# Two-layer transformer with attention, gated, expert-mixture and quantized feed-forward parts

A Trainium2 kernel in raw Bass, and a series of changes to it. Each change is traced through the code, then its result is given.

The kernel runs its layer parts one after another, each part a block in which the engines it uses, out of sync, pool, tensor, scalar and vector, have their own instruction streams. Within a part, `steps` walks the 16 batch entries (8 pairs in the last part) as a software pipeline: a few opening steps are unrolled with integer t, the middle runs in a `Fori` loop with t as a loop expression, and the tail is unrolled again. Many scratch tiles have two slots chosen by the parity of t, and matmul results pass through eight PSUM banks. Counting semaphores order the hand-overs, within the steps mostly through `ge` with counts derived from t, and `ge` emits nothing for integer counts of zero or less. Many weights of the later parts arrive by DMA in named groups that `load.start` issues and `load.wait` awaits.

## The inputs

The reference program's inputs, by name, type and shape:

~~~text
x: float32 [16, 128, 128]
fside_BxSxS_0: float32 [16, 128, 128]
itok_B_0_5: int32 [16]
itok_B_0_2: int32 [16]
itok_B_0_7: int32 [16]
L0_cond_braak_embed: float32 [6, 128]
L0_attn_Wq: float32 [128, 128]
L0_attn_Wk: float32 [128, 128]
L0_attn_Wv: float32 [128, 128]
L0_attn_Wo: float32 [128, 128]
L0_cond2_Wi0: float32 [5, 128, 512]
L0_cond2_Wi1: float32 [5, 128, 512]
L0_cond2_Wo: float32 [5, 512, 128]
L0_cond2_sWi0: float32 [128, 512]
L0_cond2_sWi1: float32 [128, 512]
L0_cond2_sWo: float32 [512, 128]
L0_cond2_g0: float32 [256, 128]
L0_cond2_g1: float32 [128, 2]
L0_ffn_Wg: float32 [128, 8]
L0_ffn_bg: float32 [8]
L0_ffn_We: float32 [8, 128, 128]
L0_ffn_be: float32 [8, 128]
L1_cond_W1: float32 [128, 32]
L1_cond_b1: float32 [32]
L1_cond_v: float32 [32]
L1_attn_Wq: float32 [128, 128]
L1_attn_Wk: float32 [128, 128]
L1_attn_Wv: float32 [128, 256]
L1_attn_Wg: float32 [128, 256]
L1_attn_Wo: float32 [256, 128]
L1_attn_gn_weight: float32 [64]
L1_cond2_weight: float32 [8, 128, 128]
L1_cond2_bias: float32 [8, 128]
L1_ffn_w1: float32 [512, 128]
L1_ffn_b1: float32 [512]
L1_ffn_w2: float32 [128, 512]
L1_ffn_b2: float32 [128]
~~~

## The kernel

This version passes the check below. Parts that the changes do not touch are left out, as marked.

~~~python
from contextlib import ExitStack
import concourse.bass as bass
from concourse import mybir
F32 = mybir.dt.float32
BF16 = mybir.dt.bfloat16
F16 = mybir.dt.float16
FP8 = mybir.dt.float8e4
I32 = mybir.dt.int32
ALU = mybir.AluOpType
ACT = mybir.ActivationFunctionType
AX = mybir.AxisListType.X
P = 128
B = 16
NEG = -1.0e30
H0, DH0 = 16, 8
HQ = 4
QUARTERS = H0 // HQ
E0, FF = 5, 512
FC = FF // P
NE = 8
A1 = 32
H1, DV1 = 4, 64
VD = H1 * DV1
PAIR = 2
PAIRS = B // PAIR
def ge(eng, sem, count):
    if isinstance(count, int) and count <= 0:
        return
    eng.wait_ge(sem, count)
def apart(eng, passed):
    eng.sem_inc(passed, 1)
def row(t):
    return slice(t, t + 1) if isinstance(t, int) else bass.ds(t, 1)
def steps(eng, lag, step, ahead=0, count=B):
    head = (max(lag, 2) + 3) // 2 * 2
    last = (count - ahead) // 2 * 2
    for t in range(head):
        step(t, t % 2, t // 2)
    with eng.Fori(head // 2, last // 2) as k:
        step(2 * k, 0, k)
        step(2 * k + 1, 1, k)
    for t in range(last, count + lag):
        step(t, t % 2, t // 2)
def live(t, lag, count=B):
    return not isinstance(t, int) or 0 <= t - lag < count
def layer0_attention(nc, D, on, mask_loads):
    sb, sem, bank, xx, ident, idx, load = on.sb, on.sem, on.bank, on.xx, on.ident, on.idx, on.load
    emb = sb("emb", [P, 6, P])
    kt = sb("kt", [P, B, P])
    vs = sb("vs", [P, 2, P])
    wqk = sb("wqk", [P, 4, P])
    wv = sb("wv", [P, P])
    wo = sb("wo", [P, P])
    rope0 = sb("rope0", [P, 4, P])
    own = sb("own", [P, HQ])
    identb = sb("identb", [P, P], BF16)
    causalf = sb("causalf", [P, P])
    causal = sb("causal", [P, HQ, P], BF16)
    qts = sb("qts", [P, 2, P])
    nmc = sb("nmc", [P, 2])
    pc = sb("pc", [P, 2, P])
    sumc = sb("sumc", [P, 2])
    rc = sb("rc", [P, 2])
    pn = sb("pn", [P, 2, P])
    pts = sb("pts", [P, 2, P])
    yts = sb("yts", [P, 2, P])
    rtmp = sb("rtmp", [P, 4, P])
    qkr = sb("qkr", [P, 2, 2, P])
    kbd = sb("kbd", [P, 2, HQ, P])
    vz = sb("vz", [P, 2, H0, 32])
    nmh = sb("nmh", [P, 2, HQ])
    ph = sb("ph", [P, 2, HQ, P])
    pth = sb("pth", [P, 2, HQ, P])
    sumh = sb("sumh", [P, 2, H0])
    rh = sb("rh", [P, H0, DH0])
    rhs_ = sb("rhs", [P, H0])
    rbt = sb("rbt", [P, P])
    aot = sb("aot", [P, P])
    s_idx, s_ident, s_x, s_emb, s_wqk, s_wvo, s_rope0, s_small0 = (sem(n) for n in (
        "s_idx", "s_ident", "s_x", "s_emb", "s_wqk", "s_wvo", "s_rope0", "s_small0"))
    s_in = [sem("s_in_first"), sem("s_in_rest")]
    s_vs = [sem("s_vs0"), sem("s_vs1")]
    (a_bf, a_zero, a_qt, a_s, a_max, a_exp, a_rec, a_pn, a_ptp, a_pt, a_ytp, a_yt, a_qk, a_vp, a_v, a_rt, a_rope, a_kbd,
     a_hs, a_hm, a_he, a_ht, a_hev_d, a_hev_a, a_pv, a_rs, a_rh, a_rbp, a_rb, a_aot, a_ow, a_x) = (sem(n) for n in (
         "a_bf", "a_zero", "a_qt", "a_s", "a_max", "a_exp", "a_rec", "a_pn", "a_ptp", "a_pt", "a_ytp", "a_yt", "a_qk",
         "a_vp", "a_v", "a_rt", "a_rope", "a_kbd", "a_hs", "a_hm", "a_he", "a_ht", "a_hev_d", "a_hev_a", "a_pv", "a_rs",
         "a_rh", "a_rbp", "a_rb", "a_aot", "a_ow", "a_x"))
    FIRST = 4
    with nc.Block() as block:
        @block.sync
        def _(sp):
            sp.dma_start(idx[:, :, :], D["idx"]).then_inc(s_idx, 16)
            sp.dma_start(emb[:, :, :], D["emb"]).then_inc(s_emb, 16)
            sp.dma_start(xx[:, 1, 0:FIRST], D["xt"][:, 0:FIRST]).then_inc(s_in[0], 16)
            sp.dma_start(kt[:, 0:FIRST], D["kt"][:, 0:FIRST]).then_inc(s_in[0], 16)
            def step(t, p, k):
                ge(sp, a_ytp, t - 1)
                sp.dma_start(vs[:, p, :], D["v"][row(t)].rearrange("o t d -> (o t) d")).then_inc(s_vs[p], 16)
                if isinstance(t, int) and t == 1:
                    sp.dma_start(xx[:, 1, FIRST:B], D["xt"][:, FIRST:B]).then_inc(s_in[1], 16)
                    sp.dma_start(kt[:, FIRST:B], D["kt"][:, FIRST:B]).then_inc(s_in[1], 16)
                    sp.dma_start(xx[:, 0], D["x"]).then_inc(s_x, 16)
                if isinstance(t, int) and t == 3:
                    load.start(sp, "gated")
            steps(sp, 0, step)
            for group in ("mixture", "pooling", "retention", "quantized"):
                load.start(sp, group)
            sp.wait_ge(s_idx, 16)
            mask_loads(sp)
        @block.gpsimd
        def _(pool):
            pool.memset(vz[:, :, :, :], 0.0).then_inc(a_zero, 1)
            pool.wait_ge(s_idx, 16)
            pool.wait_ge(s_emb, 16)
            pool.wait_ge(s_small0, 32)
            pool.wait_ge(s_in[0], 32)
            def step(t, p, k):
                if isinstance(t, int) and t == 3:
                    pool.wait_ge(s_in[1], 32)
                if live(t, -1):
                    c, q = t + 1, 1 - p
                    stage = pool.value_load(idx[0:1, 0, row(c)], min_val=0, max_val=5)
                    ge(pool, a_s, c - 1)
                    apart(pool, on.passed_pool)
                    pool.tensor_tensor(qts[:, q, :], xx[:, 1, row(c), :].rearrange("p o s -> p (o s)"),
                                       emb[:, bass.ds(stage, 1), :].rearrange("p o s -> p (o s)"),
                                       ALU.add).then_inc(a_qt, 1)
                if live(t, 0):
                    ge(pool, a_rope, t + 1)
                    ge(pool, a_hs, 4 * (t - 1))
                    apart(pool, on.passed_pool)
                    for j in range(HQ):
                        ins = pool.tensor_scalar(kbd[:, p, j, :], qkr[:, p, 1, :], own[:, j:j + 1], 1.0, ALU.mult, ALU.mult)
                    ins.then_inc(a_kbd, 1)
            step(-1, 1, -1)
            steps(pool, 0, step, ahead=1)
        @block.tensor
        def _(pe):
            pe.wait_ge(s_in[0], 32)
            pe.wait_ge(s_ident, 16)
            pe.wait_ge(s_wqk, 16)
            pe.wait_ge(s_wvo, 32)
            pe.wait_ge(a_bf, 2)
            def scores(h, q, g):
                n = 4 * h + g
                b = bank[3 + g % 2]
                ge(pe, a_he, n - 1)
                if g == 0:
                    ge(pe, a_kbd, h + 1)
                pe.matmul(b, qkr[32 * g:32 * g + 32, q, 0, :], kbd[32 * g:32 * g + 32, q, :, :],
                          start=True, stop=False)
                pe.matmul(b, identb[:, :], causal[:, :, :], start=False, stop=True).then_inc(a_hs, 1)
            def turn(h, g):
                n = 4 * h + g
                b = bank[5 + g % 2]
                ge(pe, a_he, n + 1)
                ge(pe, a_hev_d if g % 2 == 0 else a_hev_a, 2 * h + g // 2)
                for j in range(HQ):
                    ins = pe.transpose(b[:, j * P:(j + 1) * P], ph[:, g % 2, j, :], ident[:, :])
                ins.then_inc(a_ht, 1)
            def weigh(h, q, g):
                ge(pe, a_hev_d if g % 2 == 0 else a_hev_a, 2 * h + g // 2 + 1)
                if g == 0:
                    ge(pe, a_v, h + 1)
                    ge(pe, a_aot, h)
                for j in range(HQ):
                    ins = pe.matmul(bank[7][32 * g:32 * g + 32, 0:P], vz[:, q, HQ * g + j, :], pth[:, g % 2, j, :],
                                    start=(j == 0), stop=(j == HQ - 1), tile_position=(0, 32 * g))
                ins.then_inc(a_pv, 1)
            def step(t, p, k):
                c, h, o = t, t - 1, t - 2
                q = 1 - p
                if isinstance(t, int) and t == 3:
                    pe.wait_ge(s_in[1], 32)
                if live(t, 1):
                    scores(h, q, 0)
                if live(t, 2):
                    turn(o, 3)
                    ge(pe, a_rh, o + 1)
                    ge(pe, a_x, o)
                    pe.transpose(bank[1][:, 0:P], rh[:, :, :].rearrange("p h d -> p (h d)"), ident[:, :]).then_inc(a_rbp, 1)
                    weigh(o, p, 2)
                if live(t, 0):
                    ge(pe, a_pt, c + 1)
                    ge(pe, s_vs[p], 16 * (k + 1))
                    pe.matmul(bank[0][:, 0:P], vs[:, p, :], pts[:, p, :], start=True, stop=True).then_inc(a_ytp, 1)
                if live(t, 1):
                    scores(h, q, 1)
                    turn(h, 0)
                if live(t, 2):
                    weigh(o, p, 3)
                if live(t, 0):
                    ge(pe, a_yt, c + 1)
                    ge(pe, a_rt, c)
                    for j in range(4):
                        ins = pe.matmul(bank[2][:, j * P:(j + 1) * P], wqk[:, j, :], yts[:, p, :], start=True, stop=True)
                    ins.then_inc(a_qk, 1)
                    pe.matmul(bank[0][:, 0:P], yts[:, p, :], wv[:, :], start=True, stop=True).then_inc(a_vp, 1)
                if live(t, 1):
                    scores(h, q, 2)
                    turn(h, 1)
                    weigh(h, q, 0)
                if live(t, -1):
                    ge(pe, a_qt, c + 2)
                    ge(pe, a_v, c + 1)
                    pe.matmul(bank[0][:, 0:P], qts[:, q, :], kt[:, row(c + 1), :], start=True, stop=True).then_inc(a_s, 1)
                if live(t, 1):
                    scores(h, q, 3)
                if live(t, 2):
                    ge(pe, a_aot, o + 1)
                    pe.matmul(bank[1][:, 0:P], aot[:, :], wo[:, :], start=True, stop=True)
                    pe.matmul(bank[1][:, P:2 * P], wo[:, :], aot[:, :], start=True, stop=True).then_inc(a_ow, 1)
                if live(t, 1):
                    turn(h, 2)
                    weigh(h, q, 1)
                if live(t, -1):
                    ge(pe, a_pn, c + 2)
                    pe.transpose(bank[0][:, 0:P], pn[:, q, :], ident[:, :]).then_inc(a_ptp, 1)
            step(-1, 1, -1)
            steps(pe, 2, step, ahead=1)
        @block.scalar
        def _(act):
            act.dma_start(ident[:, :], D["ident"]).then_inc(s_ident, 16)
            act.dma_start(wqk[:, :, :], D["wqk"]).then_inc(s_wqk, 16)
            act.dma_start(wv[:, :], D["wv"]).then_inc(s_wvo, 16)
            act.dma_start(wo[:, :], D["wo"]).then_inc(s_wvo, 16)
            act.dma_start(causalf[:, :], D["causal"]).then_inc(s_small0, 16)
            act.dma_start(own[:, :], D["own"]).then_inc(s_small0, 16)
            act.dma_start(rope0[:, :, :], D["rope0"]).then_inc(s_rope0, 16)
            act.wait_ge(a_zero, 1)
            def exps(h, q, g):
                ge(act, a_hm, 4 * h + g + 1)
                ge(act, a_ht, 4 * h + g - 1)
                if g == 0:
                    ge(act, a_rs, h - 1)
                for j in range(HQ):
                    ins = act.activation(ph[:, g % 2, j, :], bank[3 + g % 2][:, j * P:(j + 1) * P], ACT.Exp,
                                         bias=nmh[:, g % 2, j:j + 1], accum_out=sumh[:, q, HQ * g + j:HQ * g + j + 1])
                ins.then_inc(a_he, 1)
            def turned(h, g):
                ge(act, a_ht, 4 * h + g + 1)
                ge(act, a_pv, 4 * h + g - 1)
                act.activation(pth[:, g % 2, :, :], bank[5 + g % 2], ACT.Copy).then_inc(a_hev_a, 1)
            act.preload_act_table(ACT.Exp)
            def step(t, p, k):
                c, h, o = t, t - 1, t - 2
                q = 1 - p
                if live(t, 2):
                    turned(o, 3)
                if live(t, 1):
                    exps(h, q, 0)
                if live(t, 0):
                    ge(act, a_ytp, c + 1)
                    ge(act, a_vp, c - 1)
                    act.activation(yts[:, p, :], bank[0][:, 0:P], ACT.Copy).then_inc(a_yt, 1)
                if live(t, 2):
                    ge(act, a_rbp, o + 1)
                    ge(act, a_aot, o)
                    act.activation(rbt[:, :], bank[1][:, 0:P], ACT.Copy).then_inc(a_rb, 1)
                if live(t, 1):
                    exps(h, q, 1)
                if live(t, 0):
                    ge(act, a_vp, c + 1)
                    ge(act, a_pv, 4 * (c - 1))
                    for j in range(HQ):
                        ins = act.activation(vz[:, p, j:H0:HQ, DH0 * j:DH0 * (j + 1)],
                                             bank[0][:, 0:P].rearrange("p (g j d) -> p g j d", g=4, j=HQ)[:, :, j, :],
                                             ACT.Copy)
                    ins.then_inc(a_v, 1)
                if live(t, 1):
                    turned(h, 1)
                    exps(h, q, 2)
                if live(t, -1):
                    ge(act, a_max, c + 2)
                    ge(act, a_pn, c)
                    act.activation(pc[:, q, :], bank[0][:, 0:P], ACT.Exp, bias=nmc[:, q:q + 1],
                                   accum_out=sumc[:, q:q + 1]).then_inc(a_exp, 1)
                if live(t, 1):
                    exps(h, q, 3)
                if live(t, -1):
                    ge(act, a_ptp, c + 2)
                    ge(act, a_ytp, c)
                    act.activation(pts[:, q, :], bank[0][:, 0:P], ACT.Copy).then_inc(a_pt, 1)
            step(-1, 1, -1)
            steps(act, 2, step, ahead=1)
        @block.vector
        def _(dve):
            dve.wait_ge(s_ident, 16)
            dve.tensor_copy(identb[:, :], ident[:, :]).then_inc(a_bf, 1)
            dve.wait_ge(s_small0, 32)
            dve.tensor_copy(causal[:, :, :], causalf[:, :].unsqueeze(1).to_broadcast([P, HQ, P])).then_inc(a_bf, 1)
            dve.wait_ge(s_rope0, 16)
            def maxima(h, g):
                ge(dve, a_hs, 4 * h + g + 1)
                ge(dve, a_he, 4 * h + g - 1)
                dve.tensor_reduce(nmh[:, g % 2, :], bank[3 + g % 2].rearrange("p (h k) -> p h k", h=HQ), AX, ALU.max,
                                  negate=True).then_inc(a_hm, 1)
            def turned(h, g):
# ... lines 299 to 301 left out
            def step(t, p, k):
# ... lines 303 to 330 left out
                if live(t, -1):
                    ge(dve, a_s, c + 2)
                    ge(dve, a_exp, c)
                    dve.tensor_reduce(nmc[:, q:q + 1], bank[0][:, 0:P], AX, ALU.max, negate=True).then_inc(a_max, 1)
                if live(t, 1):
                    maxima(h, 3)
# ... lines 337 to 344 left out
                if live(t, 2):
                    if isinstance(t, int) and t == 2:
                        dve.wait_ge(s_x, 16)
                    ge(dve, a_ow, o + 1)
# ... lines 349 to 353 left out
def layer0_gated_ffn(nc, D, on):
# ... lines 355 to 376 left out
    with nc.Block() as block:
        @block.sync
        def _(sp):
            def step(t, p, k):
                ge(sp, b_dn[0], t - 1)
                e = sp.value_load(idx[0:1, 1, row(t)], min_val=0, max_val=E0 - 1)
                sp.dma_start(ewi[:, p, 0, :], D["ewi0"][bass.ds(e, 1)].rearrange("o d f -> (o d) f")).then_inc(s_ew[p], 16)
                sp.dma_start(ewi[:, p, 1, :], D["ewi1"][bass.ds(e, 1)].rearrange("o d f -> (o d) f")).then_inc(s_ew[p], 16)
                sp.dma_start(ewo[:, p, :, :], D["ewo"][bass.ds(e, 1)].rearrange("o p c d -> (o p) c d")).then_inc(s_ew[p], 16)
            steps(sp, 0, step)
        @block.tensor
        def _(pe):
# ... lines 389 to 402 left out
            def step(t, p, k):
                if live(t, 0):
                    up(t, 1, load["swi"])
                if live(t, 1):
                    ge(pe, b_est, t - 2)
                    down(t - 1, 1 - p, 0, ewo[:, 1 - p])
                if live(t, 0):
                    ge(pe, s_ew[p], 48 * (k + 1))
                    up(t, 0, ewi[:, p])
                if live(t, 1):
                    down(t - 1, 1 - p, 1, load["swo"])
            steps(pe, 1, step)
            pe.wait_ge(b_est, B)
            pe.matmul(bank[6][:, 0:B], load["g0"][:, 0, :], est[:, 0, :, 0], start=True, stop=False)
            pe.matmul(bank[6][:, 0:B], load["g0"][:, 1, :], est[:, 1, :, 0], start=False, stop=True).then_inc(b_g, 1)
            pe.wait_ge(b_relu, 1)
            pe.matmul(bank[7][:, 0:B], load["g1"][:, 0, :], hgate[:, :], start=True, stop=True)
            pe.matmul(bank[7][:, B:2 * B], load["g1"][:, 1, :], hgate[:, :], start=True, stop=True).then_inc(b_l, 1)
        @block.scalar
        def _(act):
            act.preload_act_table(ACT.Gelu_apprx_tanh)
            def step(t, p, k):
                for w, lag in ((1, 0), (0, 0)):
                    if live(t, lag):
                        ge(act, b_up[w], t + 1)
                        ge(act, b_hid[w], t)
                        act.activation(gel[:, w, :], bank[2 * w], ACT.Gelu_apprx_tanh).then_inc(b_gel[w], 1)
                    if w == 1 and live(t, 2):
                        o = t - 2
                        ge(act, b_dn[0], o + 1)
                        ge(act, b_dn[1], o + 1)
                        act.activation(est[:, :, row(o), :], bank[4 + p][:, 0:2 * P].rearrange("p (w s) -> p w s", w=2),
                                       ACT.Copy).then_inc(b_est, 1)
            steps(act, 2, step)
            act.preload_act_table(ACT.Exp)
            act.wait_ge(b_d, 1)
            act.activation(eg[:, :, :], dg[:, :, :], ACT.Exp).then_inc(b_e, 1)
            act.wait_ge(b_w, 1)
            for b in range(B):
                act.activation(est1[:, b, :], est[:, 1, b, :], ACT.Copy, scale=wg[:, 1, b:b + 1]).then_inc(b_sh, 1)
        @block.vector
        def _(dve):
            def step(t, p, k):
                for w in (1, 0):
                    ge(dve, b_gel[w], t + 1)
                    ge(dve, b_dn[w], t - 1)
                    dve.tensor_tensor(hid[:, p, w, :], gel[:, w, :], bank[2 * w + 1], ALU.mult).then_inc(b_hid[w], 1)
            steps(dve, 0, step)
            dve.wait_ge(b_g, 1)
            dve.tensor_scalar(hgate[:, :], bank[6][:, 0:B], 0.0, None, ALU.max).then_inc(b_relu, 1)
            dve.wait_ge(b_l, 1)
            dve.tensor_copy(lg[:, :, :], bank[7][:, 0:2 * B].rearrange("p (w b) -> p w b", w=2)).then_inc(b_lc, 1)
            dve.wait_ge(b_lc, 1)
            dve.tensor_tensor(mg[:, :], lg[:, 0, :], lg[:, 1, :], ALU.max).then_inc(b_m, 1)
            dve.wait_ge(b_m, 1)
            dve.tensor_tensor(dg[:, :, :], lg[:, :, :], mg[:, :].unsqueeze(1).to_broadcast([P, 2, B]),
                              ALU.subtract).then_inc(b_d, 1)
            dve.wait_ge(b_e, 1)
            dve.tensor_tensor(sg[:, :], eg[:, 0, :], eg[:, 1, :], ALU.add).then_inc(b_s, 1)
            dve.wait_ge(b_s, 1)
            dve.reciprocal(rg[:, :], sg[:, :]).then_inc(b_r, 1)
            dve.wait_ge(b_r, 1)
            dve.tensor_tensor(wg[:, :, :], eg[:, :, :], rg[:, :].unsqueeze(1).to_broadcast([P, 2, B]),
                              ALU.mult).then_inc(b_w, 1)
            dve.wait_ge(b_w, 1)
            for b in range(B):
                dve.wait_ge(b_sh, b + 1)
                dve.scalar_tensor_tensor(on.c2t[:, b, :], est[:, 0, b, :], wg[:, 0, b:b + 1], est1[:, b, :],
                                         ALU.mult, ALU.add).then_inc(b_c, 1)
    on.b_c = b_c
def layer0_mixture(nc, D, on):
    sb, sem, bank, xx, ident, load = on.sb, on.sem, on.bank, on.xx, on.ident, on.load
    L = sb("L", [P, B, NE])
# ... lines 476 to 493 left out
    gs = sb("gs", [P, B, NE])
    c2s = sb("c2s", [P, 2, P])
    yw = sb("yw", [P, 2, NE, P])
    ys = sb("ys", [P, 2, P])
    xs = sb("xs", [P, 2, P])
    res1 = sb("res1", [3, NE * P])
    res2 = sb("res2", [3, NE * P])
    be1 = sb("be1", [3, NE * P], BF16)
    be2 = sb("be2", [3, NE * P], BF16)
    be3 = sb("be3", [3, NE * P], BF16)
    bsel = sb("bsel", [3, NE * P])
    bsel2 = sb("bsel2", [3, NE * P])
    beb = sb("beb", [3, NE * P], BF16)
    ones3 = sb("ones3", [3, P], BF16)
    c_ones = sem("c_ones")
    c_l, c_r, c_e, c_g, c_bias = sem("c_l"), sem("c_r"), sem("c_e"), sem("c_g"), sem("c_bias")
    c_c2, c_y, c_wa, c_wd, c_ys, c_xs, c_xp, c_xt, c_xx, c_lo, c_hi = (sem(n) for n in (
        "c_c2", "c_y", "c_wa", "c_wd", "c_ys", "c_xs", "c_xp", "c_xt", "c_xx", "c_lo", "c_hi"))
    with nc.Block() as block:
        @block.gpsimd
        def _(pool):
            def step(t, p, k):
                if live(t, 0):
                    ge(pool, c_y, t - 1)
                    pool.tensor_copy(c2s[:, p, :], on.c2t[:, row(t), :].rearrange("p o s -> p (o s)")).then_inc(c_c2, 1)
                if live(t, 2):
                    ge(pool, c_xs, t - 1)
                    pool.tensor_copy(xx[:, 0, row(t - 2), :].rearrange("p o s -> p (o s)"), xs[:, p, :]).then_inc(c_xx, 1)
            steps(pool, 2, step)
        @block.tensor
        def _(pe):
            load.wait(pe, "mixture")
            for b in range(B):
                ins = pe.matmul(bank[6][:, b * NE:(b + 1) * NE], on.c2t[:, b, :], load["wgate"][:, :], start=True, stop=True)
            ins.then_inc(c_l, 1)
            pe.wait_ge(c_bias, 1)
            pe.wait_ge(c_ones, 1)
            def step(t, p, k):
                if live(t, 0):
                    ge(pe, c_c2, t + 1)
                    ge(pe, c_lo, t - 1)
                    ge(pe, c_hi, t - 1)
                    for j in range(2):
                        b = bank[2 * p + j]
                        pe.matmul(b, ones3[:, :], beb[:, j * 512:(j + 1) * 512], start=True, stop=False)
                        ins = pe.matmul(b, c2s[:, p, :], load["we"][:, j * 512:(j + 1) * 512], start=False, stop=True)
                    ins.then_inc(c_y, 1)
                if live(t, 2):
                    o = t - 2
                    ge(pe, c_xs, o + 1)
                    ge(pe, c_xt, o - 1)
                    pe.transpose(bank[4 + p][:, 0:P], xs[:, p, :], ident[:, :]).then_inc(c_xp, 1)
            steps(pe, 2, step)
        @block.scalar
        def _(act):
            act.wait_ge(c_r, 1)
            act.activation(e2[:, :], dd[:, :], ACT.Exp).then_inc(c_e, 1)
            act.wait_ge(c_g, 1)
            def step(t, p, k):
                if live(t, 0):
                    ge(act, c_y, t + 1)
                    ge(act, c_ys, t - 1)
                    for e in range(4):
                        ins = act.activation(yw[:, p, e, :], bank[2 * p][:, e * P:(e + 1) * P], ACT.Copy,
                                             scale=gs[:, row(t), e:e + 1].rearrange("p o e -> p (o e)"))
                    ins.then_inc(c_lo, 1)
                if live(t, 2):
                    o = t - 2
                    ge(act, c_xp, o + 1)
                    act.activation(xx[:, 1, row(o), :], bank[4 + p][:, 0:P], ACT.Copy).then_inc(c_xt, 1)
            steps(act, 2, step)
        @block.vector
        def _(dve):
            load.wait(dve, "mixture")
            n = [0]
            def own(ins, sem):
                ins.then_inc(sem, 1)
            c_b = sem("c_b")
            be = load["be"]
            dve.memset(ones3[:, :], 1.0).then_inc(c_ones, 1)
            own(dve.tensor_copy(be1[:, :], be[:, :]), c_b)
            dve.wait_ge(c_b, 1)
            own(dve.tensor_tensor(res1[:, :], be[:, :], be1[:, :], ALU.subtract), c_b)
            dve.wait_ge(c_b, 2)
            own(dve.tensor_copy(be2[:, :], res1[:, :]), c_b)
            dve.wait_ge(c_b, 3)
            own(dve.tensor_tensor(res2[:, :], res1[:, :], be2[:, :], ALU.subtract), c_b)
            dve.wait_ge(c_b, 4)
            own(dve.tensor_copy(be3[:, :], res2[:, :]), c_b)
            own(dve.tensor_scalar(bsel[:, :], be1[:, :], load["sel3"][:, 0:1], None, ALU.mult), c_b)
            dve.wait_ge(c_b, 6)
            own(dve.scalar_tensor_tensor(bsel2[:, :], be2[:, :], load["sel3"][:, 1:2], bsel[:, :], ALU.mult, ALU.add), c_b)
            dve.wait_ge(c_b, 7)
            dve.scalar_tensor_tensor(beb[:, :], be3[:, :], load["sel3"][:, 2:3], bsel2[:, :], ALU.mult,
                                     ALU.add).then_inc(c_bias, 1)
            c_t = sem("c_t")
            lb = bank[6][:, 0:B * NE].rearrange("p (b e) -> p b e", e=NE)
            rank = load["rank"][:, :].unsqueeze(1).to_broadcast([P, B, NE])
            def wide(a):
                return a[:, :].unsqueeze(2).to_broadcast([P, B, NE])
            dve.wait_ge(c_l, 1)
            own(dve.tensor_tensor(L[:, :, :], lb, load["bg"][:, :].unsqueeze(1).to_broadcast([P, B, NE]), ALU.add), c_t)
            dve.wait_ge(c_t, 1)
            own(dve.tensor_reduce(m1[:, :], L[:, :, :], AX, ALU.max), c_t)
            dve.wait_ge(c_t, 2)
            own(dve.tensor_tensor(eq1[:, :, :], L[:, :, :], wide(m1), ALU.is_equal), c_t)
            dve.wait_ge(c_t, 3)
            own(dve.tensor_tensor(rk1[:, :, :], eq1[:, :, :], rank, ALU.mult), c_t)
            dve.wait_ge(c_t, 4)
            own(dve.tensor_reduce(k1[:, :], rk1[:, :, :], AX, ALU.max), c_t)
            dve.wait_ge(c_t, 5)
            own(dve.tensor_tensor(o1[:, :, :], rk1[:, :, :], wide(k1), ALU.is_equal), c_t)
            dve.wait_ge(c_t, 6)
            own(dve.scalar_tensor_tensor(L2[:, :, :], o1[:, :, :], NEG, L[:, :, :], ALU.mult, ALU.add), c_t)
            dve.wait_ge(c_t, 7)
            own(dve.tensor_reduce(m2[:, :], L2[:, :, :], AX, ALU.max), c_t)
            dve.wait_ge(c_t, 8)
            dve.tensor_tensor(dd[:, :], m2[:, :], m1[:, :], ALU.subtract).then_inc(c_r, 1)
# ... lines 612 to 614 left out
            dve.wait_ge(c_t, 10)
            own(dve.tensor_reduce(k2[:, :], rk2[:, :, :], AX, ALU.max), c_t)
            dve.wait_ge(c_t, 11)
            own(dve.tensor_tensor(o2[:, :, :], rk2[:, :, :], wide(k2), ALU.is_equal), c_t)
# ... lines 619 to 630 left out
            def step(t, p, k):
                if live(t, 0):
                    ge(dve, c_y, t + 1)
                    ge(dve, c_ys, t - 1)
                    dve.tensor_tensor(yw[:, p, 4:8, :], bank[2 * p + 1].rearrange("p (e o) -> p e o", e=4),
                                      gs[:, row(t), 4:8].rearrange("p o e -> p (o e)").unsqueeze(2).to_broadcast([P, 4, P]),
                                      ALU.mult).then_inc(c_hi, 1)
                if live(t, 1):
                    o, q = t - 1, 1 - p
                    ge(dve, c_lo, o + 1)
                    ge(dve, c_hi, o + 1)
                    ge(dve, c_xs, o - 1)
                    dve.tensor_reduce(ys[:, q, :], yw[:, q, :, :].rearrange("p e o -> p o e"), AX, ALU.add).then_inc(c_ys, 1)
                    ge(dve, c_ys, o + 1)
                    ge(dve, c_xp, o - 1)
                    ge(dve, c_xx, o - 1)
                    dve.tensor_tensor(xs[:, q, :], xx[:, 0, row(o), :].rearrange("p o s -> p (o s)"), ys[:, q, :],
                                      ALU.add).then_inc(c_xs, 1)
            steps(dve, 1, step)
def layer1_attention(nc, D, on):
# ... lines 651 to 683 left out
    with nc.Block() as block:
        @block.gpsimd
        def _(pool):
            pool.memset(qbd[:, :, :, :], 0.0).then_inc(e_zero, 1)
            pool.memset(half[:, :], -0.5).then_inc(e_half, 1)
            pool.wait_ge(e_half, 1)
            def step(t, p, k):
                if live(t, 0):
                    ge(pool, d_zp, t - 1)
                    pool.tensor_copy(xd[:, p, :], xx[:, 0, row(t), :].rearrange("p o s -> p (o s)")).then_inc(d_xd, 1)
                if live(t, 3):
                    q = 1 - p
                    ge(pool, e_ss, t - 2)
                    ge(pool, e_cg, t - 4)
                    apart(pool, on.passed_pool)
                    pool.tensor_scalar(sv[:, :], ss[:, q, :], 1e-5, 1.0, ALU.add, ALU.mult).then_inc(e_sv, 1)
                    ge(pool, e_sv, t - 2)
                    pool.tensor_tensor(rs[:, q, :], sv[:, :], half[:, :], ALU.pow).then_inc(e_rs, 1)
            steps(pool, 3, step)
        @block.tensor
        def _(pe):
# ... lines 705 to 707 left out
            def step(t, p, k):
# ... lines 709 to 733 left out
                if live(t, 1):
                    ge(pe, d_pn, t)
                    ge(pe, d_th, t + 1 if live(t, 0) else B)
                    pe.transpose(bank[6][:, 0:P], pnd[:, q, :], ident[:, :]).then_inc(d_tp, 1)
                if live(t, 4):
# ... lines 739 to 756 left out
                if live(t, 1):
                    ge(pe, d_pt, t)
                    ge(pe, d_xd, t)
                    ge(pe, d_sm, t + 1 if live(t, 0) else B)
                    pe.matmul(bank[7][:, 0:P], xd[:, q, :], pdt[:, q, :], start=True, stop=True).then_inc(d_zp, 1)
            steps(pe, 4, step)
        @block.scalar
        def _(act):
# ... lines 765 to 767 left out
            def step(t, p, k):
                q = 1 - p
                if live(t, 2):
                    ge(act, d_zp, t - 1)
                    ge(act, e_vg, t - 3)
                    act.activation(zs[:, p, :], bank[7][:, 0:P], ACT.Copy).then_inc(d_z, 1)
                if live(t, 0):
                    ge(act, d_u, t + 1)
# ... lines 776 to 781 left out
                if live(t, 2):
                    ge(act, e_rope, t - 1)
                    ge(act, e_st, t - 3)
                    for h in range(H1):
                        r = slice(32 * h, 32 * h + 32)
                        ins = act.activation(qbd[r, p, h, :], qk1[r, p, 0, :], ACT.Copy)
                    ins.then_inc(e_qbd, 1)
                    ge(act, e_vg, t - 1)
                    ge(act, e_o, t - 3)
                    act.activation(v1[:, p, :], bank[1][:, 0:VD], ACT.Copy).then_inc(e_v, 1)
                    ge(act, e_zg, t - 3)
                    act.activation(tg[:, p, :], bank[1][:, VD:2 * VD], ACT.Tanh, scale=0.5).then_inc(e_tg, 1)
# ... lines 794 to 798 left out
                if live(t, 1):
                    ge(act, d_tp, t)
                    ge(act, d_zp, t - 2)
                    act.activation(pdt[:, q, :], bank[6][:, 0:P], ACT.Copy).then_inc(d_pt, 1)
                if live(t, 3):
                    ge(act, e_tp, t - 2)
                    ge(act, e_ow, t - 4)
                    act.activation(cgt[:, q, :], bank[4][:, 0:VD], ACT.Copy).then_inc(e_ct, 1)
            steps(act, 3, step)
        @block.vector
        def _(dve):
# ... lines 810 to 813 left out
            def step(t, p, k):
# ... lines 815 to 828 left out
                if live(t, 0):
# ... lines 830 to 833 left out
                    ge(dve, d_sm, t + 1)
                    dve.tensor_reduce(nmd[:, p:p + 1], sm[:, p, :], AX, ALU.max, negate=True).then_inc(d_nm, 1)
                if live(t, 3):
                    ge(dve, e_rs, t - 2)
# ... lines 838 to 867 left out
def layer1_quantized_ffn(nc, D, on, out):
    sb, sem, bank, xx, idx, load = on.sb, on.sem, on.bank, on.xx, on.idx, on.load
    W = PAIR * P
# ... lines 871 to 880 left out
    def pair(g):
        return slice(PAIR * g, PAIR * g + PAIR) if isinstance(g, int) else bass.ds(PAIR * g, PAIR)
    with nc.Block() as block:
        @block.sync
        def _(sp):
            def step(g, p, k):
                if live(g, 2, PAIRS):
                    ge(sp, f_fin, g - 1)
                    sp.dma_start(out[pair(g - 2)].rearrange("b s d -> s b d"), fin[:, p, :, :]).then_inc(s_out[p], 16)
            steps(sp, 2, step, count=PAIRS)
            sp.wait_ge(s_out[0], 16 * (PAIRS // 2))
            sp.wait_ge(s_out[1], 16 * (PAIRS // 2))
        @block.gpsimd
        def _(pool):
            load.wait(pool, "quantized")
            def step(g, p, k):
                ge(pool, f_ys, g - 1)
                apart(pool, on.passed_pool)
                for b in range(PAIR):
                    e = pool.value_load(idx[0:1, 2, row(PAIR * g + b)], min_val=0, max_val=7)
                    ins = pool.tensor_copy(wsel[:, p, b, :], load["wsub"][:, bass.ds(e, 1), :].rearrange("p o d -> p (o d)"))
                ins.then_inc(f_w, 1)
            steps(pool, 0, step, count=PAIRS)
        @block.tensor
        def _(pe):
            load.wait(pe, "quantized")
            pe.wait_ge(f_q, 2)
            def step(g, p, k):
                q = 1 - p
                if live(g, 0, PAIRS):
                    ge(pe, f_w, g + 1)
                    ge(pe, f_ys, g - 1)
                    for b in range(PAIR):
                        ins = pe.matmul(bank[p][:, b * P:(b + 1) * P], wsel[:, p, b, 0:P], xx[:, 1, row(PAIR * g + b), :],
                                        start=True, stop=True)
                    ins.then_inc(f_y, 1)
                if live(g, 1, PAIRS):
                    ge(pe, f_ys, g)
                    ge(pe, f_hq, g - 2)
                    for c in range(FC):
                        ins = pe.matmul(bank[2 + 2 * q + c // 2][:, c % 2 * W:(c % 2 + 1) * W], load["w1f"][:, c, :],
                                        ysb[:, q, :], start=True, stop=True)
                    ins.then_inc(f_h, 1)
                if live(g, 2, PAIRS):
                    ge(pe, f_hq, g - 1)
                    ge(pe, f_o16, g - 3)
                    apart(pe, on.passed_pe)
                    for b in range(PAIR):
                        for c in range(FC):
                            ins = pe.matmul(bank[6 + p][:, b * P:(b + 1) * P], hq[:, p, c, b * P:(b + 1) * P], wq8[:, c, :],
                                            start=(c == 0), stop=(c == FC - 1))
                    ins.then_inc(f_o, 1)
            steps(pe, 2, step, count=PAIRS)
        @block.scalar
        def _(act):
            load.wait(act, "quantized")
            def step(g, p, k):
                ge(act, f_h, g + 1)
                ge(act, f_o, g - 1)
                apart(act, on.passed_act)
                for c in range(FC):
                    ins = act.activation(hq[:, p, c, :], bank[2 + 2 * p + c // 2][:, c % 2 * W:(c % 2 + 1) * W], ACT.Relu,
                                         bias=load["b1f"][:, c:c + 1], saturate=False)
                ins.then_inc(f_hq, 1)
            steps(act, 0, step, count=PAIRS)
        @block.vector
        def _(dve):
            load.wait(dve, "quantized")
            dve.tensor_copy(wq8[:, :, :], load["w2f"][:, :, :], saturate=False).then_inc(f_q, 1)
            dve.tensor_copy(bq[:, :], load["b2f"][:, :]).then_inc(f_q, 1)
            dve.wait_ge(f_q, 2)
            def step(g, p, k):
                if live(g, 0, PAIRS):
                    ge(dve, f_y, g + 1)
                    ge(dve, f_h, g - 1)
                    for b in range(PAIR):
                        ins = dve.tensor_scalar(ysb[:, p, b * P:(b + 1) * P], bank[p][:, b * P:(b + 1) * P],
                                                wsel[:, p, b, P:P + 1], None, ALU.add)
                    ins.then_inc(f_ys, 1)
                if live(g, 2, PAIRS):
                    ge(dve, f_o, g - 1)
                    ge(dve, f_fin, g - 3)
                    dve.tensor_tensor(o16[:, p, :, :], bank[6 + p][:, 0:W].rearrange("p (b d) -> p b d", b=PAIR),
                                      bq[:, :].unsqueeze(1).to_broadcast([P, PAIR, P]), ALU.add).then_inc(f_o16, 1)
                    ge(dve, f_o16, g - 1)
                    ge(dve, s_out[p], 16 * (k - 1))
                    dve.tensor_tensor(fin[:, p, :, :], o16[:, p, :, :], xx[:, 0, pair(g - 2), :], ALU.add).then_inc(f_fin, 1)
            steps(dve, 2, step, count=PAIRS)
class Loads:
    def __init__(self, sb, sem, D):
        self.sb, self.sem, self.D, self.groups, self.sems, self.tensors = sb, sem, D, {}, {}, {}
# ... lines 972 to 976 left out
    def __getitem__(self, name):
        return self.tensors[name]
# ... lines 979 to 981 left out
    def wait(self, eng, group):
        eng.wait_ge(self.sems[group], 16 * len(self.groups[group]))
class Chip:
    pass
def build(nc, D, out, last_phase=5):
    with ExitStack() as ctx:
        on = Chip()
        on.sb = lambda name, shape, dt=F32: ctx.enter_context(nc.sbuf_tensor(name, shape, dt))
        on.sem = lambda name: ctx.enter_context(nc.semaphore(name))
        ps = ctx.enter_context(nc.psum_tensor("ps", [P, 8, 512], F32))
# ... lines 992 to 997 left out
        on.passed_pool, on.passed_pe, on.passed_act = (on.sem(n) for n in ("passed_pool", "passed_pe", "passed_act"))
        on.c2t = on.sb("c2t", [P, B, P])
        load = on.load = Loads(on.sb, on.sem, D)
        load.add("gated", "swi", [P, 2, FF])
# ... lines 1002 to 1029 left out
        def phase(part, *more):
            with ExitStack() as scratch:
                on.sb = lambda name, shape, dt=F32: scratch.enter_context(nc.sbuf_tensor(name, shape, dt))
                part(nc, D, on, *more)
# ... lines 1034 to 1040 left out
        if last_phase >= 5:
            phase(layer1_quantized_ffn, out)
        else:
            src = {0: on.xx[:, 0], 1: on.c2t, 2: on.xx[:, 0], 3: on.xx[:, 0], 4: on.xx[:, 0]}[last_phase]
            s_dbg = on.sem("s_dbg")
            with nc.Block() as block:
                @block.sync
                def _(sp):
                    for g in load.groups:
                        load.wait(sp, g)
                    sp.wait_ge(on.s_mk, 16 * B)
                    sp.dma_start(out.rearrange("b s d -> s b d"), src[:, :, :]).then_inc(s_dbg, 16)
                    sp.wait_ge(s_dbg, 16)
# ... lines 1054 to 1086 left out
def layouts(i):
# ... lines 1088 to 1092 left out
    def chunks(w):
        return np.transpose(w.reshape(-1, P, w.shape[-1]), (1, 0, 2))
    def rows(v, n=P):
        return np.broadcast_to(v, (n,) + v.shape)
# ... lines 1097 to 1111 left out
    return {
        **late, "idx": np.stack([i["itok_B_0_5"], i["itok_B_0_2"], i["itok_B_0_7"]])[None],
        "x": np.transpose(i["x"], (1, 0, 2)), "xt": np.transpose(i["x"], (2, 0, 1)),
        "kt": np.transpose(i["fside_BxSxS_0"], (2, 0, 1)), "v": i["fside_BxSxS_0"],
        "emb": np.broadcast_to(i["L0_cond_braak_embed"], (P, 6, P)),
        "wqk": np.stack([wq, wq[:, swap], wk, wk[:, swap]], 1),
        "wv": np.transpose(i["L0_attn_Wv"]), "wo": np.transpose(i["L0_attn_Wo"]),
    }
def kernel(**inputs):
    import numpy as np
    import concourse.bacc as bacc
    from concourse.bass_utils import run_bass_kernel_spmd
    nc = bacc.Bacc("TRN2", target_bir_lowering=False, num_devices=1)
    arrays, D = {}, {}
    for name, a in {**layouts({k: np.asarray(v) for k, v in inputs.items()}), **constants()}.items():
        a = np.ascontiguousarray(a)
        arrays[f"in_{name}"] = a
        D[name] = nc.dram_tensor(f"in_{name}", a.shape, mybir.dt.from_np(a.dtype), kind="ExternalInput").ap()
    out = nc.dram_tensor("out_0_dram", (B, P, P), F32, kind="ExternalOutput").ap()
# ... lines 1131 to 1133 left out
~~~

## The check

Each version is built for the chip and then run in the instruction-level simulator with its race detector on. The run must end, and the outputs must be finite and agree with the reference within bounds. A version can fail by a data race (a PSUM bank conflict among them), a semaphore race, a deadlock, NaN or inf, wrong values, a read of memory that it has not written, or a refusal by the build. The simulator fills memory that was never written with NaN and refuses most reads of bytes that still belong to an earlier tile.

## Change 1, to the kernel above

~~~diff
--- before.py
+++ after.py
@@ -125,6 +125,8 @@
                     pool.tensor_tensor(qts[:, q, :], xx[:, 1, row(c), :].rearrange("p o s -> p (o s)"),
                                        emb[:, bass.ds(stage, 1), :].rearrange("p o s -> p (o s)"),
                                        ALU.add).then_inc(a_qt, 1)
+                if isinstance(t, int) and t == 0:
+                    pool.wait_ge(s_small0, 32)
                 if live(t, 0):
                     ge(pool, a_rope, t + 1)
                     ge(pool, a_hs, 4 * (t - 1))
@@ -137,10 +139,6 @@
         @block.tensor
         def _(pe):
             pe.wait_ge(s_in[0], 32)
-            pe.wait_ge(s_ident, 16)
-            pe.wait_ge(s_wqk, 16)
-            pe.wait_ge(s_wvo, 32)
-            pe.wait_ge(a_bf, 2)
             def scores(h, q, g):
                 n = 4 * h + g
                 b = bank[3 + g % 2]
~~~

The change adds a second pool wait on s_small0 at t == 0 and removes the tensor engine's opening waits on s_ident, s_wqk, s_wvo and a_bf. Two things are to be checked: whether every tensor-engine read of ident, identb and causal is still ordered after its writer by some remaining wait, and whether every tensor-engine read of wqk, wv and wo is ordered after the DMA that fills it.

The scalar engine's queue carries `ident`, `wqk`, `wv` and `wo`, then `causalf` and `own`, which together raise `s_small0` to 32. All six are 128-partition tiles, so each uses 16 DMA engines. The Trainium skill's DMA page lets an engine's semaphore increment land only after every earlier write of that engine, so `s_small0` at 32 covers the four earlier tiles. The pool's opening `pool.wait_ge(s_small0, 32)` precedes its first `a_qt`, and `ge(pe, a_qt, c + 2)` at t = -1 asks for 1 before the first matmul. Every read of `ident` is covered.

`identb` and `causal` are first read by `scores` at t = 1. At t = 0 `ge(pe, a_pt, c + 1)` asks for 1. The scalar engine signals it behind `ge(act, a_max, c + 2)`, also 1, and the vector's strict-FIFO queue holds both `tensor_copy` lines ahead of that reduction.

`wqk` and `wv` are read from t = 0 and `wo` from t = 2, all behind the same `a_qt` count. The added pool wait asks for 32 again and holds nothing.

Verdict: it passes the check.

Result: the version passed the check.

## Change 2, to the kernel above

This one passes the check and is taken as given; a later change starts from it.

~~~diff
--- before.py
+++ after.py
@@ -115,7 +115,7 @@
             pool.wait_ge(s_small0, 32)
             pool.wait_ge(s_in[0], 32)
             def step(t, p, k):
-                if isinstance(t, int) and t == 3:
+                if t == 3 if isinstance(t, int) else False:
                     pool.wait_ge(s_in[1], 32)
                 if live(t, -1):
                     c, q = t + 1, 1 - p
~~~

## Change 3, to the kernel above

~~~diff
--- before.py
+++ after.py
@@ -546,6 +546,8 @@
             steps(pe, 2, step)
         @block.scalar
         def _(act):
+            for b in range(2):
+                act.activation(c2s[:, b, :], on.c2t[:, b, :], ACT.Copy).then_inc(c_c2, 1)
             act.wait_ge(c_r, 1)
             act.activation(e2[:, :], dd[:, :], ACT.Exp).then_inc(c_e, 1)
             act.wait_ge(c_g, 1)
~~~

The change makes the scalar engine in layer0_mixture copy the first two slices of on.c2t into c2s, incrementing c_c2 each time, before its existing work. Two things are to be checked: whether each count of c_c2 that the tensor engine awaits implies that the c2s slot it then reads holds step t's data, and whether the scalar writes to c2s are ordered against the pool's writes there.

The scalar engine's two copies add 2 to `c_c2`, and the pool adds 1 per step. At t = 2 the tensor engine's `ge(pe, c_c2, t + 1)` asks for 3. The two new copies and the pool's copies for t = 0 and t = 1 already make 4, so the count is met without the pool's third copy, and slot 0 can still hold row 0. The count no longer stands for the slot.

The new loop heads the scalar stream of this block, with no wait before it. Pool steps 0 and 1 call `ge(pool, c_y, t - 1)` with -1 and 0, which emits no wait. Both engines write `c2s[:, 0, :]`, then `c2s[:, 1, :]`. The scalar engine does not await `c_c2`, and in these steps the pool awaits nothing at all, so the two writes of the same bytes are unordered: a data race.

The race is met before the misread, because the tensor engine's step 2 also asks for `c_lo` of 1, which the scalar engine signals only behind both new copies.

Verdict: it fails with a data race.

Result: the version failed with a data race.

~~~text
RaceCondition: Single-core race (core 0)
WRITE(c2s) without proper synchronization with prior op WRITE(c2s) which is Pool instruction #87, but this WRITE is only synchronized with Pool instructions through #86.
Prior Instruction I-2531 :  PL TensorCopy out=[dt.float32@c2s_set:[[256, 128], [1, 128]]] in=[dt.float32@c2t_set:[[2048, 128], [1, 128]]]  update:S[c_c2]++1
Current Instruction I-2688 : ACT Activation out=[dt.float32@c2s_set:[[256, 128], [1, 128]]] in=[dt.float32@c2t_set:[[2048, 128], [1, 128]], 0, 1, 0] func=ActivationFunctionType.Copy  update:S[c_c2]++1
~~~

## Change 4, on top of change 2

~~~diff
--- before.py
+++ after.py
@@ -32,7 +32,7 @@
 def row(t):
     return slice(t, t + 1) if isinstance(t, int) else bass.ds(t, 1)
 def steps(eng, lag, step, ahead=0, count=B):
-    head = (max(lag, 2) + 3) // 2 * 2
+    head = (lag + 3) // 2 * 2
     last = (count - ahead) // 2 * 2
     for t in range(head):
         step(t, t % 2, t // 2)
~~~

The change computes the number of unrolled opening steps in steps from lag alone, dropping the minimum of 2 on lag. Two things are to be checked: whether the pool in layer0_attention still waits on s_in[1] before reading xx[:, 1] at or beyond FIRST, and whether load.start(sp, "gated") is still issued, so that everything that needs the "gated" group finds it loaded.

With `lag` 0, `head` falls from 4 to 2, so t = 3 is a loop expression and the pool's `pool.wait_ge(s_in[1], 32)` is not emitted. Its read of slice 4 at t = 3 still follows its wait for `a_rope` of 3, step 2's rotated keys, made from matmuls behind `ge(pe, s_vs[p], 16 * (k + 1))`, here 32. That `vs` DMA follows the `xx[:, 1, FIRST:B]` DMA on one queue and the same 16 engines, and by the Trainium skill's DMA page its increments land after those earlier writes. The run gets past this place.

On the sync engine `steps(sp, 0, step)` likewise unrolls only t = 0 and 1, so `load.start(sp, "gated")` is never emitted; the loop after it names four other groups. The group's semaphore stays 0, while `Loads.wait` asks 16 per tensor. The tensor engine in `layer0_gated_ffn`, needing `load["swi"]`, parks. Then `b_up[1]` stays 0 under the scalar engine's wait for 1, `b_gel[1]` under the vector's, and `b_dn[0]` under the sync engine's at t = 2. Nobody issues the load: deadlock.

Verdict: it deadlocks.

Result: the version deadlocked.

~~~text
DeadlockException: Deadlock detected!
simulate(): machine quiescent with 46 timeline(s) still parked — deadlock:
  core 0 I-2003: parked on DeviceAcquire { device: Engine { engine: PE, component: WAIT_STAGE }, role: OTHER, parts: DeviceParts { mask: 65535, mode: 0 } }
  core 0 I-2003: parked on SemWait { wait: SyncWait { sync_type: semaphore, id: 104, ant_name: Some("s_weights_gated"), wait_mode: sem_ge_imm, wait_value: Some(64), wait_reg: None }, receive_overhead_ns: 29 }
  core 0 I-2004: parked on DeviceAcquire { device: Engine { engine: PE, component: WAIT_STAGE }, role: OTHER, parts: DeviceParts { mask: 65535, mode: 0 } }
  core 0 I-2005: parked on DeviceAcquire { device: Engine { engine: PE, component: WAIT_STAGE }, role: OTHER, parts: DeviceParts { mask: 65535, mode: 0 } }
[cut]
~~~
